# A change to a kernel

A Trainium2 kernel in Tile for eight cores. Each change is traced through the code before it is run; then its result is given, and at the end why.

## The inputs

From the reference program:

~~~python
kernel_name = 'mk_adaln_d1_jaxref_r2_58bae6'
_drawn_inputs = setup_float32
def setup_float32(seed: int=0):
    np.random.seed(seed)
    _w = jnp.asarray
    def _L0_attn_setup():
        import jax, jax.numpy as jnp
        import numpy as np
        B, T, D, H = (4, 512, 512, 16)
        key = jax.random.key(0)
        ks = jax.random.split(key, 7)
        x = jax.random.normal(ks[0], (B, T, D), dtype=jnp.float32)
        scale = 0.02
        Wq = jax.random.normal(ks[1], (D, D), dtype=jnp.float32) * scale
        Wk = jax.random.normal(ks[2], (D, D), dtype=jnp.float32) * scale
        Wv = jax.random.normal(ks[3], (D, D), dtype=jnp.float32) * scale
        bq = jax.random.normal(ks[4], (D,), dtype=jnp.float32) * scale
        bk = jax.random.normal(ks[5], (D,), dtype=jnp.float32) * scale
        bv = jax.random.normal(ks[6], (D,), dtype=jnp.float32) * scale
        temperature = jnp.ones((H, 1, 1), dtype=jnp.float32)
        return {'x': x, 'Wq': Wq, 'bq': bq, 'Wk': Wk, 'bk': bk, 'Wv': Wv, 'bv': bv, 'temperature': temperature}
    _L0_attn_in = _L0_attn_setup()
    def _L0_ffn_setup():
        import jax, jax.numpy as jnp
        import numpy as np
        CAPACITY_FACTOR = 0.5
        key = jax.random.key(0)
        ks = jax.random.split(key, 5)
        B, S, D, F = (4, 2048, 512, 2048)
        scale_in = 1.0 / np.sqrt(D)
        scale_ff = 1.0 / np.sqrt(F)
        return {'hidden_states': jax.random.normal(ks[0], (B, S, D), dtype=jnp.float32), 'w_router': jax.random.normal(ks[1], (D,), dtype=jnp.float32) * scale_in, 'W1': jax.random.normal(ks[2], (D, F), dtype=jnp.float32) * scale_in, 'b1': jnp.zeros((F,), dtype=jnp.float32), 'W2': jax.random.normal(ks[3], (F, D), dtype=jnp.float32) * scale_ff, 'b2': jnp.zeros((D,), dtype=jnp.float32)}
    _L0_ffn_in = _L0_ffn_setup()
    _L0_c = _w((lambda *s: np.random.randn(*s).astype(np.float32) * 0.05)(8, 512))
    _L0_wmod = _w((lambda *s: np.random.randn(*s).astype(np.float32) * 0.05)(512, 6 * 512) * 512 ** (-0.5))
    _d = {'L0_attn_x': _L0_attn_in['x'], 'L0_attn_Wq': _L0_attn_in['Wq'], 'L0_attn_bq': _L0_attn_in['bq'], 'L0_attn_Wk': _L0_attn_in['Wk'], 'L0_attn_bk': _L0_attn_in['bk'], 'L0_attn_Wv': _L0_attn_in['Wv'], 'L0_attn_bv': _L0_attn_in['bv'], 'L0_attn_temperature': _L0_attn_in['temperature'], 'L0_ffn_w_router': _L0_ffn_in['w_router'], 'L0_ffn_W1': _L0_ffn_in['W1'], 'L0_ffn_b1': _L0_ffn_in['b1'], 'L0_ffn_W2': _L0_ffn_in['W2'], 'L0_ffn_b2': _L0_ffn_in['b2'], 'L0_c': _L0_c, 'L0_wmod': _L0_wmod}
    _x0 = _d['L0_attn_x']
    _d['L0_attn_x'] = jax.random.normal(jax.random.fold_in(jax.random.key(0), 1), (8, 1024, 512), dtype=_x0.dtype)
    del _x0
    return _d
def setup_float32(seed=0):
    import zlib
    import numpy as np
    out = dict(_drawn_inputs(seed))
    spreads = {'L0_attn_temperature': (1.0, 0.6), 'L0_ffn_b1': (0.0, 0.8), 'L0_ffn_b2': (0.0, 0.711)}
    factors = {'L0_attn_Wq': 6.634,
     'L0_attn_bq': 8.0,
     'L0_attn_Wk': 7.442,
     'L0_attn_bk': 8.0,
     'L0_attn_Wv': 7.631,
     'L0_attn_bv': 8.0}
    for name, (base, spread) in spreads.items():
        noise = np.random.default_rng([zlib.crc32(name.encode()), seed]).standard_normal(out[name].shape)
        drawn = base * np.exp(spread * noise) if base else spread * noise
        out[name] = jnp.asarray(drawn.astype(out[name].dtype))
    for name, factor in factors.items():
        out[name] = (out[name] * factor).astype(out[name].dtype)
    return out
def setup_inputs():
    return {k: jnp.asarray(v).astype(jnp.bfloat16) for k, v in setup_float32(0).items()}
~~~

## The kernel

This version passes the check below.

~~~python
from concourse import mybir
import concourse.bass as bass
from concourse.mybir import AluOpType as Op, ActivationFunctionType as AF, AxisListType as AX, EngineType as ET
F32 = mybir.dt.float32
BF = mybir.dt.bfloat16
F16 = mybir.dt.float16
NB, H, DH, T, D, F = 8, 16, 32, 1024, 512, 2048
ALL8 = [list(range(8))]
def input_shard_spec():
    ax = ("core_a", "core_b", "hbm")
    return {
        "L0_attn_x": (None, ax, None),
        "L0_attn_temperature": (ax, None, None),
    }
def kernel(tc, ins, outs):
    with (
        tc.sbuf_pool(name="const", bufs=1) as cp,
        tc.sbuf_pool(name="b1", bufs=1) as b1,
        tc.sbuf_pool(name="b2", bufs=2) as b2,
        tc.sbuf_pool(name="b3", bufs=3) as b3,
        tc.sbuf_pool(name="b5", bufs=5) as b5,
        tc.sbuf_pool(name="ep", bufs=22) as ep,
        tc.sbuf_pool(name="st", bufs=8) as st,
        tc.psum_pool(name="ps", bufs=3) as ps,
        tc.psum_pool(name="pm", bufs=1) as pm,
        tc.tile_pool(name="dr", bufs=1, space=bass.MemoryType.DRAM) as dr,
        tc.tile_pool(name="dr2", bufs=2, space=bass.MemoryType.DRAM) as dr2,
    ):
        Body(tc, tc.nc, ins, outs[0], cp, b1, b2, b3, b5, ep, st, ps, pm, dr, dr2).run()
class Thread:
    def __init__(self, gen):
        self.gen, self.tag = gen, None
class Body:
    def __init__(self, tc, nc, ins, out, cp, b1, b2, b3, b5, ep, st, ps, pm, dr, dr2):
        self.__dict__.update(locals())
        self.X = ins["L0_attn_x"]
    def free(self, kind):
        self.lock[kind] = None
    def advance(self, t):
        tag = next(t.gen, "end")
        if tag == "end":
            self.threads.remove(t)
        t.tag = tag
    def step(self):
        for t in list(self.threads):
            if t.tag is None:
                self.advance(t)
        for kind in (("mf", "mp") if self.last == "mp" else ("mp", "mf")):
            for t in self.threads:
                if t.tag == kind and self.lock[kind] in (None, t):
                    self.lock[kind] = t
                    self.last = kind
                    self.advance(t)
                    return
    def spawn(self, gen):
        t = Thread(gen)
        self.threads.append(t)
    def bank(self, kind, dt=F32, shape=(128, 512)):
        return self.pm.tile(list(shape), dt, name=kind)
    def load_wmod(self, s):
        t = self.b3.tile([128, 4, D], BF, name="wm")
        self.nc.sync.dma_start(t[:], self.ins["L0_wmod"][:, s * D:(s + 1) * D].rearrange("(k p) n -> p k n", p=128))
        self.wmod[s] = t
    def setup(self):
        nc, cp, ins = self.nc, self.cp, self.ins
        sy = nc.sync
        cc = cp.tile([8, D], BF, name="cc")
        sy.dma_start(cc[:], ins["L0_c"][:, :])
        self.load_x(0)
        self.load_wmod(1)
        self.load_wmod(0)
        self.W = {}
        for n in ("Wk", "Wv", "Wq"):
            t = cp.tile([128, 4, D], BF, name=n)
            sy.dma_start(t[:], ins["L0_attn_" + n][:, :].rearrange("(k p) n -> p k n", p=128))
            self.W[n] = t
        tb = cp.tile([128, 2], BF, name="tb")
        nc.scalar.dma_start(tb[:], ins["L0_attn_temperature"][:, :, :].rearrange("h a b -> (h a b)").partition_broadcast(128))
        bk = cp.tile([128, D], BF, name="bk")
        nc.scalar.dma_start(bk[:], ins["L0_attn_bk"][:].partition_broadcast(128))
        idf = self.idf = cp.tile([128, 128], F32, name="idf")
        nc.gpsimd.memset(idf[:], 0.0)
        nc.gpsimd.affine_select(out=idf[:], in_=idf[:], compare_op=Op.not_equal, fill=1.0, base=0,
                                pattern=[[-1, 128]], channel_multiplier=1)
        self.idb = cp.tile([32, 32], BF, name="idb")
        nc.vector.tensor_copy(self.idb[:], idf[0:32, 0:32])
        self.idh = cp.tile([128, 128], F16, name="idh")
        nc.vector.tensor_copy(self.idh[:], idf[:])
        self.mhalf = cp.tile([128, 1], F32, name="mhalf")
        nc.gpsimd.memset(self.mhalf[:], -0.5)
        self.ones_b = cp.tile([128, 128], BF, name="ones_b")
        nc.gpsimd.memset(self.ones_b[:], 1.0)
        self.ones_f = cp.tile([128, 128], F32, name="ones_f")
        nc.gpsimd.memset(self.ones_f[:], 1.0)
        self.bm = cp.tile([128, 3, D], BF, name="bm")
        nc.gpsimd.memset(self.bm[:], 0.0)
        for i, n in enumerate(("L0_attn_bv", "L0_ffn_b2", "L0_attn_bq")):
            nc.scalar.dma_start(self.bm[0:1, i, :], ins[n][:].unsqueeze(0))
        self.tmp = cp.tile([128, 1], F32, name="tmp")
        for q in range(0, 128, 32):
            nc.gpsimd.tensor_copy(self.tmp[q:q + 32, :], tb[q:q + 32, (q // 32) % 2:(q // 32) % 2 + 1])
        self.bkt = cp.tile([128, D], F32, name="bkt")
        nc.gpsimd.tensor_scalar(self.bkt[:], bk[:], self.tmp[:], None, Op.mult)
        pt = self.bank("mf", BF, (128, 4, 8))
        for k in range(4):
            nc.tensor.transpose(pt[:, k, :], cc[:, k * 128:(k + 1) * 128], self.idb[0:8, 0:8])
        th = cp.tile([128, 4, 8], F32, name="th")
        nc.scalar.activation(th[:], pt[:], AF.Tanh, scale=0.5)
        c32 = cp.tile([128, 4, 8], F32, name="c32")
        nc.vector.tensor_scalar(c32[:], pt[:], 0.5, None, Op.mult)
        sil = cp.tile([128, 4, 8], F32, name="sil")
        nc.vector.scalar_tensor_tensor(sil[:], th[:], 1.0, c32[:], Op.add, Op.mult)
        cT = self.cT = cp.tile([128, 4, 2, 8], F16, name="cT")
        nc.vector.tensor_copy(cT[:, :, 0, :], sil[:])
        nc.vector.tensor_tensor(cT[:, :, 1, :], sil[:], cT[:, :, 0, :], Op.subtract)
        mv, rs = self.stats(self.xt[0][:])
        xn = self.b1.tile([128, D], F32, name="xn")
        nc.vector.tensor_scalar(xn[:], self.xt[0][:], mv[:, 0:1], rs[:], Op.subtract, Op.mult)
        P0 = self.ps.tile([128, 2, 512], F32, name="S")
        for s in (1, 0):
            for k in range(4):
                nc.tensor.matmul(P0[:, s, :], cT[:, k, 0, 0:1].broadcast_to([128, 128]), self.wmod[s][:, k, :],
                                 start=(k == 0), stop=(k == 3))
        xm = self.b1.tile([128, D], F32, name="xm")
        nc.vector.scalar_tensor_tensor(xm[:], P0[:, 1, :], 1.0, xn[:], Op.add, Op.mult)
        h0 = self.b2.tile([128, D], F16, name="h16")
        nc.vector.tensor_tensor(h0[:], xm[:], P0[:, 0, :], Op.add)
        return h0
    def setup2(self):
        nc, cp, ins = self.nc, self.cp, self.ins
        sy = nc.sync
        self.modd = self.dr.tile([8, 6 * D], F16, name="modd")
        self.load_wmod(2)
        brow = cp.tile([20, 128], BF, name="brow")
        todo = [1, 0, 2, 3, 4, 5]
        for i, s in enumerate(todo):
            yield "mf"
            p = self.bank("mf")
            parts = (0, 1) if s in (2, 5) else (0,)
            for k in range(4):
                for v in parts:
                    nc.tensor.matmul(p[0:8, :], self.cT[:, k, v, :], self.wmod[s][:, k, :],
                                     start=(k == 0 and v == 0), stop=(k == 3 and v == parts[-1]))
            if i + 3 < 6:
                self.load_wmod(todo[i + 3])
            yield None
            r = self.b2.tile([8, D], F16, name="modr")
            if s in (1, 4):
                nc.vector.tensor_scalar(r[:], p[0:8, :], 1.0, None, Op.add)
            elif s in (2, 5):
                ab = self.b1.tile([8, D], F32, name="mab")
                sg = self.b1.tile([8, D], F32, name="msg")
                nc.scalar.activation(ab[:], p[0:8, :], AF.Abs, scale=2.0)
                nc.vector.tensor_scalar(sg[:], p[0:8, :], 0.0, -0.5, Op.is_ge, Op.add)
                nc.vector.scalar_tensor_tensor(r[:], ab[:], 0.5, sg[:], Op.max, Op.mult)
            else:
                nc.scalar.activation(r[:], p[0:8, :], AF.Copy)
            self.free("mf")
            sy.dma_start(self.modd[:, s * D:(s + 1) * D], r[:])
            self.mod_ready += 1
            if i == 1:
                sy.dma_start(brow[0:16, :], ins["L0_ffn_b1"][:].rearrange("(f p) -> f p", p=128))
                sy.dma_start(brow[16:20, :], ins["L0_ffn_w_router"][:].rearrange("(f p) -> f p", p=128))
            if i == 4:
                self.W1 = cp.tile([128, 4, F], BF, name="W1")
                sy.dma_start(self.W1[:], ins["L0_ffn_W1"][:, :].rearrange("(k p) n -> p k n", p=128))
        yield "mf"
        p = self.bank("mf", BF, (128, 20))
        nc.tensor.transpose(p[:], brow[:], self.idb[0:20, 0:20])
        yield None
        self.bc = cp.tile([128, 20], BF, name="bc")
        nc.vector.tensor_copy(self.bc[:], p[:])
        self.free("mf")
        io = cp.tile([128, 8], F32, name="io")
        nc.gpsimd.iota(io[0:64, :], pattern=[[128, 8]], base=0, channel_multiplier=2, allow_small_or_imprecise_dtypes=True)
        nc.gpsimd.iota(io[64:128, :], pattern=[[128, 8]], base=1, channel_multiplier=2, allow_small_or_imprecise_dtypes=True)
        self.tie = cp.tile([128, 1], F32, name="tie")
        pid = nc.gpsimd.partition_id()
        nc.gpsimd.tensor_scalar(self.tie[:], io[:, bass.ds(pid, 1)], -1e-7, None, Op.mult)
        self.W2 = cp.tile([128, 16, D], BF, name="W2")
        sy.dma_start(self.W2[:], ins["L0_ffn_W2"][:, :].rearrange("(k p) n -> p k n", p=128))
        self.w_ready = True
    def load_x(self, b):
        t = self.b3.tile([128, D], BF, name="xt")
        for a in range(2):
            self.nc.sync.dma_start(t[a * 64:(a + 1) * 64, :],
                                   self.X[b, :, :].rearrange("(q a) c -> a q c", a=2)[a])
        self.xt[b] = t
    def load_mod(self, b, part):
        lo, hi = ((0, 2), (2, 5), (5, 6))[part]
        t = (self.b5 if part == 2 else self.b2).tile([128, hi - lo, D], F16, name=f"mod{part}")
        self.nc.sync.dma_start(t[:], self.modd[b, lo * D:hi * D].rearrange("(s c) -> s c", c=D).partition_broadcast(128))
        return t
    def stats(self, src):
        nc, st = self.nc, self.st
        s6 = st.tile([128, 6], F32, name="s6")
        mv = st.tile([128, 2], F32, name="mv")
        rs = st.tile([128, 1], F32, name="rs")
        nc.vector.bn_stats(s6[:], src)
        nc.vector.bn_aggr(mv[:], s6[:])
        nc.gpsimd.tensor_scalar(rs[:], mv[:, 1:2], 1e-5, None, Op.add)
        nc.gpsimd.tensor_tensor(rs[:], rs[:], self.mhalf[:], Op.pow)
        return mv, rs
    def norm(self, src, mv, rs, scale, shift, pool, name, fast=False):
        nc = self.nc
        eng = nc.vector if fast else nc.gpsimd
        xn = self.b1.tile([128, D], F32, name="xn")
        eng.tensor_scalar(xn[:], src, mv[:, 0:1], rs[:], Op.subtract, Op.mult)
        xm = self.b1.tile([128, D], F32, name="xm")
        eng.tensor_tensor(xm[:], xn[:], scale, Op.mult)
        h = pool.tile([128, D], F16, name=name)
        eng.tensor_tensor(h[:], xm[:], shift, Op.add)
        return h
    def transposes(self, h):
        p = self.bank("mp", F16, (128, 4, 128))
        for k in range(4):
            self.nc.tensor.transpose(p[:, k, :], h[:, k * 128:(k + 1) * 128], self.idh[:])
        return p
    def prologue(self, b, h=None):
        nc = self.nc
        if b + 1 < NB:
            self.load_x(b + 1)
        if h is None:
            while self.mod_ready < 2:
                yield None
            xt = self.xt[b]
            m = self.load_mod(b, 0)
            mv, rs = self.stats(xt[:])
            yield None
            h = self.norm(xt[:], mv, rs, m[:, 1, :], m[:, 0, :], self.b2, "h16")
            for _ in range(3):
                yield None
        yield "mp"
        p = self.transposes(h)
        yield None
        hT = self.b2.tile([128, 4, 128], F16, name="hT")
        nc.scalar.activation(hT[:], p[:], AF.Copy)
        self.free("mp")
        yield "mp"
        p = self.bank("mp")
        for k in range(4):
            nc.tensor.matmul(p[:], hT[:, k, :], self.W["Wk"][:, k, :], start=(k == 0), stop=(k == 3))
        yield None
        K = self.b2.tile([128, D], F16, name="K")
        nc.vector.scalar_tensor_tensor(K[:], p[:], self.tmp[:], self.bkt[:], Op.mult, Op.add)
        self.free("mp")
        K2 = self.b2.tile([128, D], F16, name="K2")
        nc.sync.dma_start(K2[64:128, :], K[0:64, :])
        nc.sync.dma_start(K2[0:64, :], K[64:128, :])
        yield "mp"
        p = self.bank("mp")
        for k in range(4):
            nc.tensor.matmul(p[:], hT[:, k, :], self.W["Wv"][:, k, :], start=(k == 0), stop=False)
        nc.tensor.matmul(p[:], self.ones_b[:], self.bm[:, 0, :], start=False, stop=True)
        yield None
        V = self.b2.tile([128, D], F16, name="V")
        nc.scalar.activation(V[:], p[:], AF.Copy)
        self.free("mp")
        self.blk[b] = dict(K=K, K2=K2, V=V)
        yield "mp"
        p = self.bank("mp", F32, (128, 4, 128))
        for j in range(4):
            for k in range(4):
                nc.tensor.matmul(p[:, j, :], self.W["Wq"][:, k, j * 128:(j + 1) * 128], hT[:, k, :],
                                 start=(k == 0), stop=False)
            nc.tensor.matmul(p[:, j, :], self.bm[:, 2, j * 128:(j + 1) * 128], self.ones_b[:],
                             start=False, stop=True)
        yield None
        qT = self.b2.tile([128, 4, 128], BF, name="qT")
        nc.scalar.activation(qT[:], p[:], AF.Copy)
        self.free("mp")
        self.blk[b]["qT"] = qT
    def s_mm(self, g):
        nc = self.nc
        b, i = divmod(g, 16)
        a, j, h = i // 8, (i // 2) % 4, i % 2
        B = self.blk[b]
        S = self.ps.tile([128, 2, 512], F32, name="S")
        for sh in range(2):
            src = B["K"] if sh == a else B["K2"]
            q = sh * 64 + h * 32
            nc.tensor.matmul(S[:, sh, :], src[q:q + 32, j * 128:(j + 1) * 128], B["V"][q:q + 32, :],
                             start=True, stop=True, tile_position=(q, 0))
        self.S[g] = S
    def s_max(self, g):
        m = self.st.tile([128, 1], F32, name="mx")
        self.nc.vector.tensor_reduce(m[:], self.S[g][:], AX.XY, Op.max, negate=True)
        self.mx[g] = m
    def s_exp(self, g):
        b, i = divmod(g, 16)
        if i == 0:
            self.Z[b] = self.b2.tile([128, 16], F32, name="Z")
            self.E[b] = []
        e = self.ep.tile([128, 2, 512], BF, name="e")
        self.nc.scalar.activation(e[:].rearrange("p a b -> p (a b)"), self.S[g][:].rearrange("p a b -> p (a b)"), AF.Exp,
                                  bias=self.mx[g][:], accum_out=self.Z[b][:, i:i + 1])
        self.E[b].append(e)
        del self.S[g], self.mx[g]
    def epilogue(self, b):
        nc = self.nc
        fast = b == NB - 1
        B, Z, E = self.blk[b], self.Z[b], self.E[b]
        rz = self.b2.tile([128, 16], F32, name="rz")
        nc.vector.reciprocal(rz[:], Z[:])
        qz = self.b2.tile([128, 2, 4, 2, 32], BF, name="qz")
        for a in range(2):
            for h in range(2):
                nc.gpsimd.tensor_tensor(
                    qz[:, a, :, h, :], B["qT"][:, :, a * 64 + h * 32:a * 64 + h * 32 + 32],
                    rz[:].rearrange("p (a j h) -> p a j h", a=2, j=4)[:, a, :, h].unsqueeze(2).broadcast_to([128, 4, 32]), Op.mult)
        while self.mod_ready < 6:
            yield None
        M = self.load_mod(b, 1)
        gb = self.load_mod(b, 2)[:, 0, :]
        yield None
        yield "mp"
        p = self.bank("mp")
        for a in range(2):
            for j in range(4):
                for h in range(2):
                    for sh in range(2):
                        q = sh * 64 + h * 32
                        nc.tensor.matmul(p[q:q + 32, :], qz[:, a, j, h, :], E[a * 8 + j * 2 + h][:, sh, :],
                                         start=(a == 0 and j == 0), stop=(a == 1 and j == 3), tile_position=(0, q))
            yield "mp" if a == 0 else None
        t = self.b1.tile([128, D], F32, name="agt")
        nc.vector.tensor_tensor(t[:], p[:], M[:, 0, :], Op.mult)
        self.free("mp")
        x2 = self.b5.tile([128, D], F32, name="x2")
        (nc.vector if fast else nc.gpsimd).tensor_tensor(x2[:], t[:], self.xt[b][:], Op.add)
        yield None
        if not fast:
            yield None
        mv, rs = self.stats(x2[:])
        yield None
        h = self.norm(x2[:], mv, rs, M[:, 2, :], M[:, 1, :], self.b5, "h2", fast)
        if not fast:
            for _ in range(3):
                yield None
        yield "mp"
        p = self.transposes(h)
        yield None
        h2T = self.b3.tile([128, 4, 128], F16, name="h2T")
        nc.scalar.activation(h2T[:], p[:], AF.Copy)
        self.free("mp")
        B.update(h2T=h2T, h2=h, x2=x2, gb=gb)
        yield "mp"
        p = self.bank("mp")
        for k in range(4):
            nc.tensor.matmul(p[:, 0:1], h2T[:, k, :], self.bc[:, 16 + k:17 + k], start=(k == 0), stop=(k == 3))
        yield None
        sc = self.st.tile([128, 1], F32, name="sc")
        nc.vector.tensor_tensor(sc[:], p[:, 0:1], self.tie[:], Op.add)
        nsc = self.st.tile([128, 1], F32, name="nsc")
        nc.gpsimd.tensor_scalar(nsc[:], sc[:], -1.0, None, Op.mult)
        dg = self.b1.tile([128, 128], F32, name="dg")
        nc.gpsimd.tensor_scalar(dg[:], self.idf[:], sc[:], None, Op.mult)
        yield None
        yield "mp"
        nc.tensor.matmul(p[:, 128:256], self.ones_f[:], dg[:], start=True, stop=True)
        yield None
        row = self.b1.tile([1, 128], F32, name="row")
        nc.scalar.activation(row[:], p[0:1, 128:256], AF.Copy)
        self.free("mp")
        sig = self.st.tile([128, 1], F32, name="sig")
        nc.scalar.activation(sig[:], sc[:], AF.Tanh, scale=0.5)
        rows = self.dr2.tile([1, 8, 128], F32, name="rows")
        with self.tc.collective(replica_groups=ALL8, shared_outs=[rows[:]], sems=1) as cc:
            inc = cc.remote_dma_broadcast_einops(rows[:], row[:], remote_sem=cc.sems[0], repeat="R p f -> S p R f")
            cc.wait_inc(cc.sems[0], inc, acquire=[rows[:]])
        rb = self.b1.tile([128, 8 * 128], F32, name="rb")
        nc.sync.dma_start(rb[:], rows[0, :, :].rearrange("r f -> (r f)").partition_broadcast(128))
        for _ in range(8):
            yield None
        sm = self.st.tile([128, 1], F32, name="sm")
        junk = self.b1.tile([128, 8 * 128], BF, name="junk")
        nc.scalar.activation(junk[:], rb[:], AF.Sign, bias=nsc[:], accum_out=sm[:])
        yield None
        ct = self.st.tile([128, 1], F32, name="ct")
        nc.vector.tensor_scalar(ct[:], sm[:], 0.0, 0.5, Op.is_lt, Op.mult)
        coef = self.st.tile([128, 1], F32, name="coef")
        nc.vector.scalar_tensor_tensor(coef[:], sig[:], 1.0, ct[:], Op.add, Op.mult)
        B["coef"] = coef
    def ff1(self, b, gelu):
        nc = self.nc
        while "h2T" not in self.blk[b]:
            yield None
        h2T = self.blk[b]["h2T"]
        g = self.b2.tile([128, 16, 128], F16, name="g")
        self.blk[b]["g"] = g
        for u in range(4):
            yield "mf"
            p = self.bank("mf", F32, (128, 4, 128))
            for f in range(4):
                for k in range(4):
                    nc.tensor.matmul(p[:, f, :], self.W1[:, k, (u * 4 + f) * 128:(u * 4 + f + 1) * 128], h2T[:, k, :],
                                     start=(k == 0), stop=(k == 3))
            yield None
            nc.vector.tensor_tensor(g[:, u * 4:u * 4 + 4, :], p[:],
                                    self.bc[:, u * 4:u * 4 + 4].unsqueeze(2).broadcast_to([128, 4, 128]), Op.add)
            self.free("mf")
            if gelu:
                nc.scalar.activation(g[:, u * 4:u * 4 + 4, :], g[:, u * 4:u * 4 + 4, :], AF.Gelu_apprx_tanh)
    def ff2(self, b):
        nc = self.nc
        B = self.blk[b]
        yield "mf"
        p = self.bank("mf")
        for u in range(4):
            for f in range(u * 4, u * 4 + 4):
                nc.tensor.matmul(p[:], B["g"][:, f, :], self.W2[:, f, :], start=(f == 0), stop=False)
            if u < 3:
                yield "mf"
        nc.tensor.matmul(p[:], self.ones_b[:], self.bm[:, 1, :], start=False, stop=True)
        yield None
        while "coef" not in B:
            yield None
        fast = b == NB - 1
        eng = nc.vector if fast else nc.gpsimd
        w = self.b1.tile([128, D], F32, name="w")
        nc.vector.scalar_tensor_tensor(w[:], p[:], B["coef"][:], B["h2"][:], Op.mult, Op.add)
        self.free("mf")
        w2 = self.b1.tile([128, D], F32, name="w2")
        eng.tensor_tensor(w2[:], w[:], B["gb"], Op.mult)
        fin = self.b2.tile([128, D], BF, name="fin")
        eng.tensor_tensor(fin[:], w2[:], B["x2"][:], Op.add)
        self.send(b, fin)
    def send(self, b, fin):
        ev = self.b1.tile([128, 8, D], BF, name="ev")
        with self.tc.collective(replica_groups=ALL8, shared_outs=[ev[:]], sems=1) as cc:
            inc = cc.remote_dma_broadcast_einops(ev[:], fin[:], remote_sem=cc.sems[0], repeat="R p f -> S p R f")
            cc.wait_inc(cc.sems[0], inc, acquire=[ev[:]])
        for a in range(2):
            self.nc.sync.dma_start(self.out[b, :, :].rearrange("(r q a) c -> a q r c", r=8, a=2)[a],
                                   ev[a * 64:(a + 1) * 64, :, :])
    def ffn(self):
        nc = self.nc
        while not self.w_ready:
            yield None
        for grp in ((0, 1), (2, 3), (4, 5), (6,), (7,)):
            tail = len(grp) == 1
            for b in grp:
                while b not in self.blk:
                    yield None
                yield from self.ff1(b, tail)
            if not tail:
                yield None
                for b in grp:
                    g = self.blk[b]["g"][:].rearrange("p f t -> p (f t)")
                    nc.scalar.activation(g, g, AF.Gelu_apprx_tanh)
            for b in grp:
                yield from self.ff2(b)
    def run(self):
        self.blk, self.S, self.mx, self.Z, self.E, self.xt, self.wmod = {}, {}, {}, {}, {}, {}, {}
        self.threads, self.lock, self.last = [], {"mp": None, "mf": None}, "mp"
        self.mod_ready, self.w_ready = 0, False
        with self.tc.manual_schedule(engines={ET.PE, ET.Activation, ET.DVE}):
            h0 = self.setup()
            t0 = Thread(self.prologue(0, h0))
            self.threads.append(t0)
            while 0 not in self.blk:
                self.step()
            self.spawn(self.setup2())
            self.spawn(self.ffn())
            self.main()
    def main(self):
        N = NB * 16
        self.s_mm(0)
        self.s_mm(1)
        self.s_max(0)
        for g in range(N):
            b, i = divmod(g, 16)
            if i == 0:
                if b > 0:
                    self.spawn(self.epilogue(b - 1))
                if b + 1 < NB:
                    self.spawn(self.prologue(b + 1))
            if g + 1 < N:
                self.s_max(g + 1)
            self.s_exp(g)
            if g + 2 < N:
                self.s_mm(g + 2)
            self.step()
        self.spawn(self.epilogue(NB - 1))
        while self.threads:
            self.step()
~~~

## The check

Each version is built for the chip and then run in the instruction-level simulator with its race detector on. The run must end, and the outputs must be finite and agree with the reference within bounds. A version can fail by a data race, a semaphore race, a deadlock, NaN or inf, wrong values, a read of memory that it has not written, or a refusal by the build. The simulator fills memory that was never written with NaN and refuses most reads of bytes that still belong to an earlier tile. Tile gives a tile its slot at its first write; tiles of one tag take their slots in the order in which the code first writes them, while other ready work may be reordered; a deadlock over slots is found when the kernel is built. The race detector takes semaphore waits and drains, with what follows from them, as order. Queue order serves between TensorE's matmuls and transposes, except in the row-tile case below; on another engine it does not order a compute instruction's write after an earlier compute instruction's read, whatever the distance. It also counts as data races, when nothing orders them, two engines on one PSUM bank and 32-partition quadrant, reads included; two matmuls from different row tiles of one tiling mode into one bank and quadrant; and two Pool instructions in which different Q7 cores both read or both write the same 16 partitions, the cores being counted from each operand's start partition. A wait on an engine's compute instruction covers its earlier compute instructions. Most reads of SBUF or PSUM bytes last written under another tensor's name are refused, padding included.

## Change 1, to the kernel above

~~~diff
--- before.py
+++ after.py
@@ -18,6 +18,7 @@
         tc.sbuf_pool(name="b1", bufs=1) as b1,
         tc.sbuf_pool(name="b2", bufs=2) as b2,
         tc.sbuf_pool(name="b3", bufs=3) as b3,
+        tc.sbuf_pool(name="b4", bufs=4) as b4,
         tc.sbuf_pool(name="b5", bufs=5) as b5,
         tc.sbuf_pool(name="ep", bufs=22) as ep,
         tc.sbuf_pool(name="st", bufs=8) as st,
@@ -26,12 +27,12 @@
         tc.tile_pool(name="dr", bufs=1, space=bass.MemoryType.DRAM) as dr,
         tc.tile_pool(name="dr2", bufs=2, space=bass.MemoryType.DRAM) as dr2,
     ):
-        Body(tc, tc.nc, ins, outs[0], cp, b1, b2, b3, b5, ep, st, ps, pm, dr, dr2).run()
+        Body(tc, tc.nc, ins, outs[0], cp, b1, b2, b3, b4, b5, ep, st, ps, pm, dr, dr2).run()
 class Thread:
     def __init__(self, gen):
-        self.gen, self.tag = gen, None
+        self.gen, self.tag, self.bank = gen, None, None
 class Body:
-    def __init__(self, tc, nc, ins, out, cp, b1, b2, b3, b5, ep, st, ps, pm, dr, dr2):
+    def __init__(self, tc, nc, ins, out, cp, b1, b2, b3, b4, b5, ep, st, ps, pm, dr, dr2):
         self.__dict__.update(locals())
         self.X = ins["L0_attn_x"]
     def free(self, kind):
@@ -41,20 +42,33 @@
         if tag == "end":
             self.threads.remove(t)
         t.tag = tag
-    def step(self):
+    def lights(self):
         for t in list(self.threads):
             if t.tag is None:
                 self.advance(t)
-        for kind in (("mf", "mp") if self.last == "mp" else ("mp", "mf")):
-            for t in self.threads:
-                if t.tag == kind and self.lock[kind] in (None, t):
-                    self.lock[kind] = t
-                    self.last = kind
-                    self.advance(t)
-                    return
-    def spawn(self, gen):
+    def pick(self, kind):
+        for t in sorted(self.threads, key=lambda t: t.pri):
+            tag = (t.tag or "").rstrip("-")
+            if tag in (kind, "any") and self.lock[kind] in (None, t):
+                self.lock[kind] = t
+                t.bank = kind
+                cost = 0.3 if t.tag.endswith("-") else 1.0
+                self.advance(t)
+                return cost
+        return 0
+    def units(self, budget=2.0):
+        while budget > 0:
+            c = self.pick("mp")
+            budget -= c
+            d = self.pick("mf") if budget > 0 else 0
+            budget -= d
+            if not c and not d:
+                return
+    def spawn(self, gen, pri=1):
         t = Thread(gen)
+        t.pri = pri
         self.threads.append(t)
+        return t
     def bank(self, kind, dt=F32, shape=(128, 512)):
         return self.pm.tile(list(shape), dt, name=kind)
     def load_wmod(self, s):
@@ -74,6 +88,12 @@
             t = cp.tile([128, 4, D], BF, name=n)
             sy.dma_start(t[:], ins["L0_attn_" + n][:, :].rearrange("(k p) n -> p k n", p=128))
             self.W[n] = t
+        self.bm = cp.tile([128, 3, D], BF, name="bm")
+        nc.gpsimd.memset(self.bm[:], 0.0)
+        for i, n in enumerate(("L0_attn_bv", "L0_ffn_b2", "L0_attn_bq")):
+            sy.dma_start(self.bm[0:1, i, :], ins[n][:].unsqueeze(0))
+        self.load_x(1)
+        self.load_wmod(2)
         tb = cp.tile([128, 2], BF, name="tb")
         nc.scalar.dma_start(tb[:], ins["L0_attn_temperature"][:, :, :].rearrange("h a b -> (h a b)").partition_broadcast(128))
         bk = cp.tile([128, D], BF, name="bk")
@@ -92,10 +112,6 @@
         nc.gpsimd.memset(self.ones_b[:], 1.0)
         self.ones_f = cp.tile([128, 128], F32, name="ones_f")
         nc.gpsimd.memset(self.ones_f[:], 1.0)
-        self.bm = cp.tile([128, 3, D], BF, name="bm")
-        nc.gpsimd.memset(self.bm[:], 0.0)
-        for i, n in enumerate(("L0_attn_bv", "L0_ffn_b2", "L0_attn_bq")):
-            nc.scalar.dma_start(self.bm[0:1, i, :], ins[n][:].unsqueeze(0))
         self.tmp = cp.tile([128, 1], F32, name="tmp")
         for q in range(0, 128, 32):
             nc.gpsimd.tensor_copy(self.tmp[q:q + 32, :], tb[q:q + 32, (q // 32) % 2:(q // 32) % 2 + 1])
@@ -104,6 +120,11 @@
         pt = self.bank("mf", BF, (128, 4, 8))
         for k in range(4):
             nc.tensor.transpose(pt[:, k, :], cc[:, k * 128:(k + 1) * 128], self.idb[0:8, 0:8])
+        P0 = self.ps.tile([128, 2, 512], F32, name="S")
+        warm = cp.tile([128, 512], BF, name="warm")
+        nc.vector.memset(warm[:], 0.0)
+        for _ in range(8):
+            nc.tensor.matmul(P0[:, 0, :], warm[:, 0:128], warm[:], start=True, stop=True)
         th = cp.tile([128, 4, 8], F32, name="th")
         nc.scalar.activation(th[:], pt[:], AF.Tanh, scale=0.5)
         c32 = cp.tile([128, 4, 8], F32, name="c32")
@@ -116,21 +137,21 @@
         mv, rs = self.stats(self.xt[0][:])
         xn = self.b1.tile([128, D], F32, name="xn")
         nc.vector.tensor_scalar(xn[:], self.xt[0][:], mv[:, 0:1], rs[:], Op.subtract, Op.mult)
-        P0 = self.ps.tile([128, 2, 512], F32, name="S")
         for s in (1, 0):
-            for k in range(4):
-                nc.tensor.matmul(P0[:, s, :], cT[:, k, 0, 0:1].broadcast_to([128, 128]), self.wmod[s][:, k, :],
-                                 start=(k == 0), stop=(k == 3))
+            self.mod_bcast(P0[:, s, :], 0, s)
         xm = self.b1.tile([128, D], F32, name="xm")
         nc.vector.scalar_tensor_tensor(xm[:], P0[:, 1, :], 1.0, xn[:], Op.add, Op.mult)
         h0 = self.b2.tile([128, D], F16, name="h16")
         nc.vector.tensor_tensor(h0[:], xm[:], P0[:, 0, :], Op.add)
         return h0
+    def mod_bcast(self, p, b, s):
+        for k in range(4):
+            self.nc.tensor.matmul(p, self.cT[:, k, 0, b:b + 1].broadcast_to([128, 128]), self.wmod[s][:, k, :],
+                                  start=(k == 0), stop=(k == 3))
     def setup2(self):
         nc, cp, ins = self.nc, self.cp, self.ins
         sy = nc.sync
         self.modd = self.dr.tile([8, 6 * D], F16, name="modd")
-        self.load_wmod(2)
         brow = cp.tile([20, 128], BF, name="brow")
         todo = [1, 0, 2, 3, 4, 5]
         for i, s in enumerate(todo):
@@ -141,8 +162,6 @@
                 for v in parts:
                     nc.tensor.matmul(p[0:8, :], self.cT[:, k, v, :], self.wmod[s][:, k, :],
                                      start=(k == 0 and v == 0), stop=(k == 3 and v == parts[-1]))
-            if i + 3 < 6:
-                self.load_wmod(todo[i + 3])
             yield None
             r = self.b2.tile([8, D], F16, name="modr")
             if s in (1, 4):
@@ -158,6 +177,11 @@
             self.free("mf")
             sy.dma_start(self.modd[:, s * D:(s + 1) * D], r[:])
             self.mod_ready += 1
+            if s in (0, 1):
+                while not self.mod1_done:
+                    yield None
+            if i + 3 < 6:
+                self.load_wmod(todo[i + 3])
             if i == 1:
                 sy.dma_start(brow[0:16, :], ins["L0_ffn_b1"][:].rearrange("(f p) -> f p", p=128))
                 sy.dma_start(brow[16:20, :], ins["L0_ffn_w_router"][:].rearrange("(f p) -> f p", p=128))
@@ -172,16 +196,19 @@
         nc.vector.tensor_copy(self.bc[:], p[:])
         self.free("mf")
         io = cp.tile([128, 8], F32, name="io")
-        nc.gpsimd.iota(io[0:64, :], pattern=[[128, 8]], base=0, channel_multiplier=2, allow_small_or_imprecise_dtypes=True)
-        nc.gpsimd.iota(io[64:128, :], pattern=[[128, 8]], base=1, channel_multiplier=2, allow_small_or_imprecise_dtypes=True)
-        self.tie = cp.tile([128, 1], F32, name="tie")
+        nc.gpsimd.iota(io[:], pattern=[[128, 8]], base=0, channel_multiplier=0, allow_small_or_imprecise_dtypes=True)
+        self.tie = cp.tile([128, 128], F32, name="tie")
+        nc.gpsimd.iota(self.tie[:], pattern=[[1, 2], [2, 64]], base=0, channel_multiplier=0,
+                       allow_small_or_imprecise_dtypes=True)
+        ioc = cp.tile([128, 1], F32, name="ioc")
         pid = nc.gpsimd.partition_id()
-        nc.gpsimd.tensor_scalar(self.tie[:], io[:, bass.ds(pid, 1)], -1e-7, None, Op.mult)
+        nc.gpsimd.tensor_scalar(ioc[:], io[:, bass.ds(pid, 1)], 1.0, None, Op.mult)
+        nc.gpsimd.tensor_scalar(self.tie[:], self.tie[:], ioc[:], -1e-7, Op.add, Op.mult)
         self.W2 = cp.tile([128, 16, D], BF, name="W2")
         sy.dma_start(self.W2[:], ins["L0_ffn_W2"][:, :].rearrange("(k p) n -> p k n", p=128))
         self.w_ready = True
     def load_x(self, b):
-        t = self.b3.tile([128, D], BF, name="xt")
+        t = self.b4.tile([128, D], BF, name="xt")
         for a in range(2):
             self.nc.sync.dma_start(t[a * 64:(a + 1) * 64, :],
                                    self.X[b, :, :].rearrange("(q a) c -> a q c", a=2)[a])
@@ -218,9 +245,27 @@
         return p
     def prologue(self, b, h=None):
         nc = self.nc
-        if b + 1 < NB:
-            self.load_x(b + 1)
-        if h is None:
+        if b == 1:
+            xt = self.xt[1]
+            mv, rs = self.stats(xt[:])
+            xn = self.b1.tile([128, D], F32, name="xn")
+            nc.vector.tensor_scalar(xn[:], xt[:], mv[:, 0:1], rs[:], Op.subtract, Op.mult)
+            yield "mp"
+            p = self.bank("mp")
+            self.mod_bcast(p[:], 1, 1)
+            yield None
+            xm = self.b1.tile([128, D], F32, name="xm")
+            nc.vector.scalar_tensor_tensor(xm[:], p[:], 1.0, xn[:], Op.add, Op.mult)
+            self.free("mp")
+            yield "mp"
+            p = self.bank("mp")
+            self.mod_bcast(p[:], 1, 0)
+            yield None
+            h = self.b2.tile([128, D], F16, name="h16")
+            nc.vector.tensor_tensor(h[:], xm[:], p[:], Op.add)
+            self.free("mp")
+            self.mod1_done = True
+        elif b > 1:
             while self.mod_ready < 2:
                 yield None
             xt = self.xt[b]
@@ -228,9 +273,12 @@
             mv, rs = self.stats(xt[:])
             yield None
             h = self.norm(xt[:], mv, rs, m[:, 1, :], m[:, 0, :], self.b2, "h16")
-            for _ in range(3):
+            for _ in range(2):
                 yield None
-        yield "mp"
+        if b == 0:
+            self.load_x(2)
+            self.load_x(3)
+        yield "mp-"
         p = self.transposes(h)
         yield None
         hT = self.b2.tile([128, 4, 128], F16, name="hT")
@@ -245,8 +293,16 @@
         nc.vector.scalar_tensor_tensor(K[:], p[:], self.tmp[:], self.bkt[:], Op.mult, Op.add)
         self.free("mp")
         K2 = self.b2.tile([128, D], F16, name="K2")
-        nc.sync.dma_start(K2[64:128, :], K[0:64, :])
-        nc.sync.dma_start(K2[0:64, :], K[64:128, :])
+        if b == 0:
+            p = self.ps.tile([128, 2, 512], F32, name="S")[:, 0, :]
+            for k in range(4):
+                for a in range(2):
+                    nc.tensor.matmul(p[a * 64:a * 64 + 64, :], hT[:, k, 64 - a * 64:128 - a * 64], self.W["Wk"][:, k, :],
+                                     start=(k == 0), stop=(k == 3), tile_position=(0, a * 64))
+            nc.vector.scalar_tensor_tensor(K2[:], p, self.tmp[:], self.bkt[:], Op.mult, Op.add)
+        else:
+            nc.sync.dma_start(K2[64:128, :], K[0:64, :])
+            nc.sync.dma_start(K2[0:64, :], K[64:128, :])
         yield "mp"
         p = self.bank("mp")
         for k in range(4):
@@ -312,7 +368,8 @@
             yield None
         M = self.load_mod(b, 1)
         gb = self.load_mod(b, 2)[:, 0, :]
-        yield None
+        if not fast:
+            yield None
         yield "mp"
         p = self.bank("mp")
         for a in range(2):
@@ -328,49 +385,49 @@
         self.free("mp")
         x2 = self.b5.tile([128, D], F32, name="x2")
         (nc.vector if fast else nc.gpsimd).tensor_tensor(x2[:], t[:], self.xt[b][:], Op.add)
-        yield None
         if not fast:
             yield None
         mv, rs = self.stats(x2[:])
-        yield None
+        if not fast:
+            yield None
+        if b + 4 < NB:
+            self.load_x(b + 4)
         h = self.norm(x2[:], mv, rs, M[:, 2, :], M[:, 1, :], self.b5, "h2", fast)
         if not fast:
-            for _ in range(3):
-                yield None
-        yield "mp"
+            yield None
+        yield "mp-"
         p = self.transposes(h)
         yield None
         h2T = self.b3.tile([128, 4, 128], F16, name="h2T")
         nc.scalar.activation(h2T[:], p[:], AF.Copy)
         self.free("mp")
         B.update(h2T=h2T, h2=h, x2=x2, gb=gb)
-        yield "mp"
+        yield "mp-"
         p = self.bank("mp")
         for k in range(4):
-            nc.tensor.matmul(p[:, 0:1], h2T[:, k, :], self.bc[:, 16 + k:17 + k], start=(k == 0), stop=(k == 3))
-        yield None
+            nc.tensor.matmul(p[:, 0:128], self.bc[:, 16 + k:17 + k].broadcast_to([128, 128]), h2T[:, k, :],
+                             start=(k == 0), stop=(k == 3))
+        yield None
+        st = self.b1.tile([128, 128], F32, name="sct")
+        nc.vector.tensor_tensor(st[:], p[:, 0:128], self.tie[:], Op.add)
+        self.free("mp")
         sc = self.st.tile([128, 1], F32, name="sc")
-        nc.vector.tensor_tensor(sc[:], p[:, 0:1], self.tie[:], Op.add)
+        dg = self.b1.tile([128, 128], F32, name="dg")
+        nc.vector.tensor_tensor_reduce(dg[:], st[:], self.idf[:], 1.0, 0.0, Op.mult, Op.add, sc[:])
         nsc = self.st.tile([128, 1], F32, name="nsc")
         nc.gpsimd.tensor_scalar(nsc[:], sc[:], -1.0, None, Op.mult)
-        dg = self.b1.tile([128, 128], F32, name="dg")
-        nc.gpsimd.tensor_scalar(dg[:], self.idf[:], sc[:], None, Op.mult)
-        yield None
-        yield "mp"
-        nc.tensor.matmul(p[:, 128:256], self.ones_f[:], dg[:], start=True, stop=True)
-        yield None
-        row = self.b1.tile([1, 128], F32, name="row")
-        nc.scalar.activation(row[:], p[0:1, 128:256], AF.Copy)
-        self.free("mp")
         sig = self.st.tile([128, 1], F32, name="sig")
-        nc.scalar.activation(sig[:], sc[:], AF.Tanh, scale=0.5)
         rows = self.dr2.tile([1, 8, 128], F32, name="rows")
         with self.tc.collective(replica_groups=ALL8, shared_outs=[rows[:]], sems=1) as cc:
-            inc = cc.remote_dma_broadcast_einops(rows[:], row[:], remote_sem=cc.sems[0], repeat="R p f -> S p R f")
+            inc = cc.remote_dma_broadcast_einops(rows[:], st[0:1, :], remote_sem=cc.sems[0], repeat="R p f -> S p R f")
             cc.wait_inc(cc.sems[0], inc, acquire=[rows[:]])
+        yield None
+        nc.scalar.activation(sig[:], sc[:], AF.Tanh, scale=0.5)
+        yield None
+        yield None
         rb = self.b1.tile([128, 8 * 128], F32, name="rb")
         nc.sync.dma_start(rb[:], rows[0, :, :].rearrange("r f -> (r f)").partition_broadcast(128))
-        for _ in range(8):
+        for _ in range(2):
             yield None
         sm = self.st.tile([128, 1], F32, name="sm")
         junk = self.b1.tile([128, 8 * 128], BF, name="junk")
@@ -388,19 +445,28 @@
         h2T = self.blk[b]["h2T"]
         g = self.b2.tile([128, 16, 128], F16, name="g")
         self.blk[b]["g"] = g
+        def evac(u, p, kind):
+            nc.vector.tensor_tensor(g[:, u * 4:u * 4 + 4, :], p[:],
+                                    self.bc[:, u * 4:u * 4 + 4].unsqueeze(2).broadcast_to([128, 4, 128]), Op.add)
+            self.free(kind)
+            if gelu:
+                nc.scalar.activation(g[:, u * 4:u * 4 + 4, :], g[:, u * 4:u * 4 + 4, :], AF.Gelu_apprx_tanh)
+        pend = []
         for u in range(4):
-            yield "mf"
-            p = self.bank("mf", F32, (128, 4, 128))
+            yield "any" if not pend else ("mf" if pend[0][2] == "mp" else "mp")
+            kind = self.ft.bank
+            p = self.bank(kind, F32, (128, 4, 128))
             for f in range(4):
                 for k in range(4):
                     nc.tensor.matmul(p[:, f, :], self.W1[:, k, (u * 4 + f) * 128:(u * 4 + f + 1) * 128], h2T[:, k, :],
                                      start=(k == 0), stop=(k == 3))
-            yield None
-            nc.vector.tensor_tensor(g[:, u * 4:u * 4 + 4, :], p[:],
-                                    self.bc[:, u * 4:u * 4 + 4].unsqueeze(2).broadcast_to([128, 4, 128]), Op.add)
-            self.free("mf")
-            if gelu:
-                nc.scalar.activation(g[:, u * 4:u * 4 + 4, :], g[:, u * 4:u * 4 + 4, :], AF.Gelu_apprx_tanh)
+            pend.append((u, p, kind))
+            if self.extra and len(pend) < 2 and u < 3:
+                continue
+            yield None
+            for e in pend:
+                evac(*e)
+            pend = []
     def ff2(self, b):
         nc = self.nc
         B = self.blk[b]
@@ -430,6 +496,10 @@
         with self.tc.collective(replica_groups=ALL8, shared_outs=[ev[:]], sems=1) as cc:
             inc = cc.remote_dma_broadcast_einops(ev[:], fin[:], remote_sem=cc.sems[0], repeat="R p f -> S p R f")
             cc.wait_inc(cc.sems[0], inc, acquire=[ev[:]])
+        self.spawn(self.write(b, ev))
+    def write(self, b, ev):
+        for _ in range(4):
+            yield None
         for a in range(2):
             self.nc.sync.dma_start(self.out[b, :, :].rearrange("(r q a) c -> a q r c", r=8, a=2)[a],
                                    ev[a * 64:(a + 1) * 64, :, :])
@@ -452,35 +522,46 @@
                 yield from self.ff2(b)
     def run(self):
         self.blk, self.S, self.mx, self.Z, self.E, self.xt, self.wmod = {}, {}, {}, {}, {}, {}, {}
-        self.threads, self.lock, self.last = [], {"mp": None, "mf": None}, "mp"
-        self.mod_ready, self.w_ready = 0, False
-        with self.tc.manual_schedule(engines={ET.PE, ET.Activation, ET.DVE}):
+        self.threads, self.lock, self.extra = [], {"mp": None, "mf": None}, False
+        self.mod_ready, self.w_ready, self.mod1_done = 0, False, False
+        with self.tc.manual_schedule(engines={ET.PE, ET.Activation, ET.DVE, ET.SP}):
             h0 = self.setup()
-            t0 = Thread(self.prologue(0, h0))
-            self.threads.append(t0)
+            self.spawn(self.prologue(0, h0))
             while 0 not in self.blk:
-                self.step()
-            self.spawn(self.setup2())
-            self.spawn(self.ffn())
+                self.lights()
+                self.units(0.5)
+            self.spawn(self.prologue(1))
+            self.spawn(self.setup2(), 2)
+            self.ft = self.spawn(self.ffn(), 3)
             self.main()
     def main(self):
-        N = NB * 16
+        N = NB * 8
         self.s_mm(0)
         self.s_mm(1)
         self.s_max(0)
-        for g in range(N):
-            b, i = divmod(g, 16)
-            if i == 0:
-                if b > 0:
-                    self.spawn(self.epilogue(b - 1))
-                if b + 1 < NB:
-                    self.spawn(self.prologue(b + 1))
-            if g + 1 < N:
-                self.s_max(g + 1)
-            self.s_exp(g)
-            if g + 2 < N:
-                self.s_mm(g + 2)
-            self.step()
+        self.s_exp(0)
+        self.s_max(1)
+        for k in range(N):
+            b, i = divmod(k, 8)
+            if i == 0 and b > 0:
+                self.spawn(self.epilogue(b - 1), 0)
+            if i == 4 and b + 2 < NB:
+                self.spawn(self.prologue(b + 2))
+            last = k == N - 1
+            if not last:
+                while (k + 1) // 8 not in self.blk:
+                    self.lights()
+                    self.units(1.0)
+                self.s_mm(2 * k + 2)
+                self.s_mm(2 * k + 3)
+            self.s_exp(2 * k + 1)
+            self.lights()
+            self.units()
+            if not last:
+                self.s_max(2 * k + 2)
+                self.s_exp(2 * k + 2)
+                self.s_max(2 * k + 3)
         self.spawn(self.epilogue(NB - 1))
         while self.threads:
-            self.step()
+            self.lights()
+            self.units(1.0)
~~~

### Trace

1. The diff in order.
 - New pool `b4` (4 bufs), which takes `xt` from `b3`.
 - `step` becomes `lights`, `pick` and `units`, with priorities and an "any" tag.
 - `bm` loads move to `nc.sync`; `load_x(1)` and `load_wmod(2)` move into `setup`.
 - `P0` (tag `S`) is allocated earlier and eight `warm` matmuls write it.
 - `mod_bcast` is new. Prologue 1 uses it on bank `mp`, and `mod1_done` gates `wm` reuse.
 - `tie` becomes a [128,128] row form.
 - K2 of block 0 comes from matmuls into an `S` tile.
 - The epilogue computes scores as rows (`sct`, `tensor_tensor_reduce`); `row` and its matmul go.
 - `ff1` may use either bank. The output DMAs go to a thread `write`.
 - SP joins the manual schedule, and `main` runs 64 double steps.

2. PSUM. `S` is 3 x 2 banks and `mp` and `mf` are one each: 8, full as before. No new PSUM tag appears. `warm` is memset before `matmul(P0[:, 0, :], warm[:, 0:128], warm[:], ...)`. `mod_bcast` then starts its own group with `start=(k == 0)`, so the zeros do not matter.

3. K2 of block 0. For a=0 the output is p[0:64] from hT columns 64:128; for a=1 it is p[64:128] from columns 0:64. That is the half swap of the DMAs. Do the two interleaved groups clear each other's bits? By the Trainium skill's PSUM page a zero region is bank x quadrants written; the groups hold quadrants 0-1 and 2-3. Both use row position 0, so they are different column tiles, not row tiles. `tmp` repeats with period 64 partitions, and `bkt = bk * tmp` does too, so the scaling is right.

4. `wm` slots (3): wmod 1, 0, 2 fill them. `load_wmod(3)` takes slot 1's place and `load_wmod(4)` that of 0. Does prologue 1 read them afterwards? `while not self.mod1_done` holds both loads until its two `mod_bcast` calls are emitted. Prologue 1 needs only `mp` and setup2 only `mf`, so the wait ends.

5. First trips by hand. Before `main`, prologue 0 has emitted its q matmuls.
 - k=0: qT is evacuated, prologue 1 runs its first bcast, setup2 runs i=0.
 - k=1: mod_ready=1, second bcast.
 - k=2: mod1_done, wmod 3 loaded, i=1.
 - k=3..6: mod_ready 2, 3, 4, 5.
 - k=7: mod_ready=6, brow transpose.
 - k=8: w_ready; epilogue 0 starts and loads its mods.
 - k=9: both halves of its attention matmuls are emitted, at priority 0.

6. Is that soon enough for `ep` (22 slots)? `s_exp(22)` comes at the end of k=10 and needs e 0 free. `s_mm(25)`, which waits on exp 22 through `S`, comes at k=11. The reader of e 0 stands in PE order at k=9, so no circle closes. Later blocks have their mods ready and meet `mp` one step after spawning, in k=8b+9 or soon after.

7. Two-slot tags. Prologue b+2 starts at k=8b+4 and writes K five or more steps later (k=9 for b=0). The last `s_mm` of block b is emitted at k=8b+6. qT of b+2 follows K by two units, after epilogue b read the old qT at k=8b+8. `blk[1]` appears at k=5, before it is needed at k=7.

8. `xt` (4 slots): 0 and 1 load in setup, 2 and 3 in prologue 0. `self.load_x(b + 4)` follows the x2 add, the last reader of xt[b]. Prologue 4 starts at k=20; epilogue 0 has loaded xt[4] by about k=12. The key exists.

9. Scores. `bc` broadcast as stationary gives every partition the same row, `st[p, t]`. `tie` holds a + 2q at column a*64 + q, plus 128*pid, times -1e-7: the same value as the old partition form. `io` with multiplier 0 gives 128*pid on every partition. The reduce with `idf` adds only zeros to st[p,p], so `sc` equals its entry in row 0, which is broadcast. Sign still gives 0 for a token against itself. `st` is written whole before row 0 is sent. The local `st` does not hide `self.st`. `sct` has one slot, whose next DVE write waits for the send; that closes by dependency.

10. Engine legality. The reduce has both inputs in SBUF, both from partition 0. The f16 x bf16 matmul with a step-0 stationary already has the form of `cT` x `wmod`. The two-level iota pattern counts 2*64=128 elements against a flat 128-column output; how the builder compares the shapes is not shown. The argument form of `tensor_tensor_reduce` is not shown either.

11. Locks. `self.extra` stays False, so `ff1` emits one unit, yields, evacuates and frees `kind`. `self.ft.bank` is set in `pick` just before the advance. An "any" holder of `mp` frees it at the next `lights`. ff2 holds `mf` while it awaits coef, and the epilogue uses only `mp`, so coef can arrive.

12. `ev` has one slot, and `write` comes late. If a send is in `lights` L0, its thread first advances at L1 and emits the output DMAs at L5. In the pair (0,1) ff2 of the next block can emit four mf units in two to four steps, so its send falls at L2 to L4. The second send is thus written before the first tile's reads. Does this deadlock?

13. The release of ev(0) depends on all its accessors, so send(1) waits for write(0) on SP. A circle needs an SP instruction ahead of write(0) that depends on send(1). By count: rows(1) at k=23, coef(1) at k=29, send(0) near k=30, send(1) near k=32-34, write(0) near k=35. SP entries before it include rb(2) at k=34, whose rows(2) collective is at k=31, before send(1). The K2 DMAs of prologue 5 near k=33 rest on a Pool norm at k=29. The mod loads for epilogue 3 use slots freed long before. None depends on send(1), as Pool is not in the manual schedule. The pair (2,3) keeps this phase, and rows(6) near k=63 precedes send(5). For 6 and 7 a whole ff1 separates the sends. Which engine carries the remote DMA is not printed; were it SP, this would hang.

14. Space. Growth is about 1 KiB for `xt`, 1 for `warm` and 1 for `tie` and `sct`, less 0.5 for `row`. The rough total is near 196 KiB of about 208, so it is not close.

15. No certain fault was found. The riskiest access is the early second `ev` write; it is closed by the release on all accessors and by rows(2) standing ahead of send(1). What remains is the carrier engine of the collective and the builder's view of the iota. The forecast is a pass, with a slot deadlock as the next candidate.

Verdict before the run: it passes the check (chance of passing: 71 in 100).

### Result

The version passed the check.

## Why change 1 passed

A near version deadlocked:

~~~text
concourse.bass_interp.DeadlockException: Deadlock detected!
Tile xt_570 (needed by I-571, InstDMACopy from kernel.py::213) is waiting for a slot of tag 'xt' (without tag= or offset=, a tile's tag is its name) of pool 'b4' (bufs=4); all of that tag's slots are held by xt_132, xt_150, xt_227, xt_368.
Tile mp_696 (needed by I-697, InstMatmult from kernel.py::308) is waiting for a slot of tag 'mp' (without tag= or offset=, a tile's tag is its name) of pool 'pm' (bufs=1); all of that tag's slots are held by mp_645.
If the tiles on a line above must be live at the same time, raise bufs= for their tag or give some of them another tag.
[cut]
~~~

From that version to this one:

~~~diff
--- before.py
+++ after.py
@@ -276,6 +276,7 @@
             for _ in range(2):
                 yield None
-        if b + 2 < NB and b > 0 or b == 0:
-            self.load_x(b + 2)
+        if b == 0:
+            self.load_x(2)
+            self.load_x(3)
         yield "mp-"
         p = self.transposes(h)
@@ -390,4 +391,6 @@
         if not fast:
             yield None
+        if b + 4 < NB:
+            self.load_x(b + 4)
         h = self.norm(x2[:], mv, rs, M[:, 2, :], M[:, 1, :], self.b5, "h2", fast)
         if not fast:
~~~

The place most likely to break was the load of `xt[4]`, now that `ET.SP` is in `manual_schedule` and SP keeps the written order.

In the near version prologue 2 reached `self.load_x(b + 2)` at k=7 by hand count. All four `xt` slots were held, and the slot of `xt[0]` is freed only after epilogue 0's x2 add, which reads `self.xt[b]`. Epilogue 0 starts at k=8. Its `M = self.load_mod(b, 1)` is also an SP DMA, so it stood behind the blocked load, while the x2 add needs `t`, which needs `M[:, 0, :]`.

The message names that wait: `xt_570` against `xt_132`, `xt_150`, `xt_227`, `xt_368`. The second line is likely its consequence: `mp_645` is likely epilogue 0's attention bank, unread for want of M, and `mp_696` the next user.

In this version only xt 0 to 3 load ahead, and `self.load_x(b + 4)` follows, in the same epilogue, both `load_mod(b, 1)` on SP and the x2 add. Nothing that add needs stands behind the load.

The rule comes from the code and message: a load waiting for a slot must not precede, on an ordered queue, a load its release needs. The original kernel left SP out of `engines=`.

On a chip. No chip run of this version is shown, and a pass in the simulator leaves that open.

The trace in hindsight. The forecast was right. Step 8 decided it: `self.load_x(b + 4)` follows the x2 add, the last reader. It closed the slot but did not set the load against `load_mod` on SP, the order the near version broke. The trace spent its main deadlock argument on `ev` in steps 12 and 13. The counts of step 12 hold for the pair (0,1), but most of those in step 13 are one to three steps early. At k=17 `pick("mf")` gives the second unit to the ffn thread, so the second half of epilogue 1's attention falls to k=18, rows(1) to k=24 and coef(1) to k=30. By the same count send(0) and rows(2) come at k=32, send(1) and rb(2) at k=35, the K2 DMAs of prologue 5 at k=36 and write(0) at k=37. rows(2) still precedes send(1), so what step 13 says of rb(2) stands.

Step 14 is false: "near 196 KiB of about 208, so it is not close". With 32-byte padding the printed SBUF tiles sum to 210,720 bytes, about 205.8 KiB, some 2.2 KiB under 208.

Step 13 left the collective's carrier engine open, and step 10 the iota shape and the `tensor_tensor_reduce` form. The pass shows that the build took both forms and that no hang followed; the carrier stays unprinted.

To carry over. When an engine that issues DMAs joins a manual schedule, check for each prefetch into a full tag that every load needed by the slot's last reader is written earlier on that queue.
